# A change to a kernel

A Trainium2 kernel in raw Bass. Each change is traced through the code before it is run; then its result is given, and at the end why.

## The inputs

From the reference program:

~~~python
kernel_name = 'mk_sandwich_d2_jaxref_r8_966fe1'
~~~

The reference program's inputs, by name, type and shape:

~~~text
L0_attn_hidden_states: float32 [2, 512, 512]
L0_attn_W_in: float32 [2048, 512]
L0_attn_conv_w: float32 [1024, 4]
L0_attn_conv_b: float32 [1024]
L0_attn_W_x: float32 [64, 1024]
L0_attn_W_dt: float32 [1024, 32]
L0_attn_b_dt: float32 [1024]
L0_attn_A_log: float32 [1024, 16]
L0_attn_D: float32 [1024]
L0_attn_W_out: float32 [512, 1024]
L0_ffn_gate_qweight: int32 [64, 1376]
L0_ffn_gate_scales: float16 [4, 1376]
L0_ffn_gate_zeros: int32 [4, 172]
L0_ffn_up_qweight: int32 [64, 1376]
L0_ffn_up_scales: float16 [4, 1376]
L0_ffn_up_zeros: int32 [4, 172]
L0_ffn_down_qweight: int32 [172, 512]
L0_ffn_down_scales: float16 [11, 512]
L0_ffn_down_zeros: int32 [11, 64]
L1_attn_Wq: float32 [512, 16, 32]
L1_attn_bq: float32 [16, 32]
L1_attn_Wk: float32 [512, 16, 1]
L1_attn_bk: float32 [16, 1]
L1_attn_Wv: float32 [512, 16, 1]
L1_attn_bv: float32 [16, 1]
L1_ffn_gate_w: float32 [512, 8]
L1_ffn_up_w: float32 [512, 1024]
L1_ffn_down_w: float32 [1024, 512]
L1_ffn_fc1_w: float32 [512, 256]
L1_ffn_fc2_w: float32 [256, 512]
L1_ffn_expert_w: float32 [256, 256]
L1_ffn_ln_gamma: float32 [512]
L1_ffn_ln_beta: float32 [512]
~~~

## The kernel

This version passes the check below. Parts that the changes do not touch are left out, as marked.

~~~python
import numpy as np
import concourse.bass as bass
from concourse import mybir
from contextlib import ExitStack
F32 = mybir.dt.float32
F16 = mybir.dt.float16
F32R = mybir.dt.float32r
I32 = mybir.dt.int32
ALU = mybir.AluOpType
ACT = mybir.ActivationFunctionType
AX = mybir.AxisListType
P = 128
NB = 2
L = 512
NT = L // P
H = 512
# ... lines 17 to 23 left out
IC = -(-INTER // P)
# ... lines 25 to 41 left out
TINY = 1e-20
EPS = 1e-5
EPS16 = float(np.float16(1e-5))
EPS_RMS = 1e-6
# ... lines 46 to 52 stand in the diff
def on_pool(i):
    c, q = divmod(i, QP)
    if c in POOL_OWN:
        return q in POOL_OWN[c]
    return q in POOL_C[0 if c in POOL_MORE else 1 if c in POOL_LESS else c % 2]
# ... lines 58 to 61 left out
SIDE = {(0, 0): [("gate", 0, 1)], (0, 1): [("gate", 0, 2), ("gate", 0, 3)], (0, 2): [("gate", 0, 4), ("dt", 2)],
        (0, 3): [("gate", 0, 5), ("gate", 0, 6)], (1, 0): [("gate", 0, 7), ("tr", "ssm", 1, 0), ("tr", "ssm", 1, 1)],
        (1, 1): [("tr", "ssm", 1, 2), ("tr", "ssm", 1, 3), ("dt", 3)], (1, 2): [("x", 1, 0)], (1, 3): [("x", 1, 1)],
        (2, 0): [("cv", 1, 0)], (2, 1): [("x", 1, 2)], (2, 2): [("cv", 1, 1)], (2, 3): [("x", 1, 3), ("cv", 1, 2)],
        (3, 0): [("cv", 1, 3)], (3, 1): [("x", 1, 4)], (3, 2): [("x", 1, 5), ("cv", 1, 4)], (3, 3): [("cv", 1, 5)],
        (4, 0): [("x", 1, 6)], (4, 1): [("cv", 1, 6)], (4, 2): [("x", 1, 7)], (4, 3): [("dt", 7), ("cv", 1, 7)],
        (5, 0): [("gate", 1, 0)], (5, 1): [("gate", 1, 1)], (5, 2): [("ssm", 1)],
        (6, 0): [("ms", 1)], (6, 1): [("gate", 1, 2)], (6, 2): [("dt", 8)], (6, 3): [("gate", 1, 3)],
        (7, 1): [("gate", 1, 4)], (7, 2): [("gate", 1, 5)],
# ... lines 71 to 86 stand in the diff
    items = []
    if cc + 2 < NCH and s == 0 and ("dt", cc + 2) not in OWN_PLACE:
        items += [("dt", cc + 2)]
    return items + SIDE.get((cc, s), [])
def pair_of(item):
    for cc in range(NCH):
        for s in range(GN):
            if item in side_work(cc, s):
                return cc * QP + 2 * s
    return None
def pe_order():
    items = [("tr", "ssm", 0, t) for t in range(NT)] + [("x", 0, c) for c in range(DC)]
    items += [("dt", 0), ("dt", 1), ("gate", 0, 0)] + [("spread", k) for k in range(1, KH)]
    for cc in range(NCH):
        for s in range(GN):
            items += [item for item in side_work(cc, s) if item[0] != "cv"]
    items += [("out", 1, t) for t in range(NT)]
    for i in range(IC):
        items += [("g", 0, i), ("u", 0, i)]
# ... lines 106 to 118 stand in the diff
        for i in range(MI):
            items += [("up", b, i)]
            if b == 0 and i == 1:
                items += [("routed", 0, NT - 1)]
            if b == 0 and i == 1:
                items += [("tr", "att", 1, t) for t in range(NT)]
            if b == 0 and i == 2:
                items += [("qkv", 1)]
            if b == 0 and i == MI - 1:
                items += [("tr", "moe", 1, t) for t in range(NT)]
    return {item: n for n, item in enumerate(items)}
def ln_order():
    groups = [("ssm", 1), ("out", 0), ("ffn", 0), ("out", 1), ("ffn", 1)]
    for b in range(NB):
        groups += [("ffn16", b), ("att", b), ("atto", b), ("moe", b)]
# ... lines 134 to 138 left out
    groups += [("ssm", 0)]
    return {g: n for n, g in enumerate(groups)}
def build(nc, x_in, ident_in, meanmat_in, shift_in, shifts_in, w_in, conv_in, par_in, alog_in, wx_in, wdt_in,
# ... lines 142 to 144 left out
    LN = ln_order()
    NG = len(LN)
    XN = {}
    for item in WORK:
        if item[0] == "tr":
# ... lines 150 to 154 left out
    with ExitStack() as ctx:
# ... lines 156 to 168 left out
        mv = at("mv", 17, [NG, NT, 2])
        std = at("std", 18, [NG, NT])
        rstd = at("rstd", 18.5, [NG, NT])
# ... lines 172 to 180 left out
        asum = at("asum", 19, [NT])
        avar = at("avar", 19.03125, [NT])
        nmean = at("nmean", 19.0625, [NT])
        spare = at("spare", 185, [H])
        fnmr = at("fnmr", 26.9375, [NT])
        nmr1 = at("nmr1", 206.25, [NT])
        fnmr1 = at("fnmr1", 206.5, [NT])
# ... lines 188 to 218 left out
        ssm = at("ssm", 199, [L])
# ... lines 220 to 226 left out
        obuf = [at("obuf0", 195, [NT, H]), at("obuf1", 141, [NT, H])]
# ... lines 228 to 247 left out
        xnc = at("xnc", 149, [2, H])
# ... lines 249 to 261 left out
        xTa = [at("xTa0", 171, [KH, L]), at("xTa1", 97, [KH, L])]
# ... lines 263 to 270 left out
        for name, kb, kb_hi, shape in (("up", 43, 155, [KH, MI * P]), ("down", 59, 81, [MI, H]),
                                       ("wr", 131, 141, [KH, H]), ("gate", 21, 24.5, [KH, NE])):
# ... lines 273 to 294 left out
        psum = ctx.enter_context(nc.psum_tensor("psum", [P, 8, L], F32))
# ... lines 296 to 329 left out
        stats_ready = sem("stats_ready")
# ... lines 331 to 371 left out
        nmr_ready = sem("nmr_ready")
        snmr_ready = sem("snmr_ready")
        fnmr_ready = sem("fnmr_ready")
# ... lines 375 to 415 left out
        def wait_taken(eng, item):
            eng.wait_ge(taken_sem(item), ring(item)[1] + 1)
# ... lines 418 to 423 left out
        def _(sp_):
# ... lines 425 to 539 left out
            for h in range(KH):
                wait_taken(sp_, ("wr", h))
# ... lines 542 to 579 left out
        def _(pe):
# ... lines 581 to 584 left out
            def turn(layer, b, t, src):
                item = ("tr", layer, b, t)
                start(item)
                pe.wait_ge(xn_ready, XN[item[1:]] + 1)
                n = t if (layer, b) == ("ffn", 1) else XN[item[1:]] % 2
                for k in range(KH):
                    last = pe.transpose(bank(item)[:, k * P:(k + 1) * P], src[:, n, k * P:(k + 1) * P], ident[:])
                last.then_inc(work_ready, 1)
# ... lines 593 to 657 left out
            def wr_part(h):
                item = ("wr", h)
                start(item)
                for m in range(LAT):
                    wait_taken(pe, ("w1", m))
# ... lines 663 to 684 left out
            def qkv_part(b):
                pe.wait_ge(ld_att, 16 * 7)
                pe.wait_ge(wq_done, 2)
                for t in range(NT):
                    wait_taken(pe, ("tr", "att", b, t))
                start(("qkv", b))
                for t in range(NT):
                    last = product(("qkv", b), [(xTa[b][:, k, t * P:(t + 1) * P], wqkv[:, k, :]) for k in range(KH)],
# ... lines 693 to 699 left out
            for t in range(NT):
                turn("ssm", 0, t, xn)
                keep_clock(2 if t < NT - 1 else 6)
            for t in range(NT):
                wait_taken(pe, ("tr", "ssm", 0, t))
# ... lines 705 to 752 left out
            for cc in range(NCH):
                b, c = divmod(cc, DC)
                for s in range(GN):
                    for item in side_work(cc, s):
                        if item[0] == "dt":
                            dt_part(item[1])
                        if item[0] == "tr":
                            turn(*item[1:], xn)
# ... lines 761 to 764 left out
                        if item[0] == "w1":
                            w1_part(item[1])
                        if item[0] == "wr":
                            wr_part(item[1])
                        if item[0] == "x":
                            if item[2] == 0:
                                for t in range(NT):
                                    wait_taken(pe, ("tr", "ssm", 1, t))
                            x_part(*item[1:])
                        if item[0] == "cv":
                            conv_part(item[2])
                        if item[0] == "ssm":
# ... lines 777 to 806 left out
            for b in range(NB):
                for t in range(NT):
                    wait_taken(pe, ("tr", "ffn", b, t))
# ... lines 810 to 824 left out
                for i in range(IC):
# ... lines 826 to 828 left out
                    for j, name in enumerate("gu"):
                        item = (name, b, i)
                        start(item)
                        parts = []
                        for kk in range(KH):
                            w = slice((2 * kk + j) * P, (2 * kk + j + 1) * P)
# ... lines 835 to 852 stand in the diff
                return halves(w_hi[:, k, cols], w_lo[:, k, cols], v_hi, v_lo)
            def mw_ready(n, count):
                pe.wait_ge(mw_hi[n], count)
                pe.wait_ge(mw_lo[n], count)
            for b in range(NB):
                for t in range(NT):
                    wait_taken(pe, ("tr", "moe", b, t))
# ... lines 860 to 866 left out
                def routed(t):
# ... lines 868 to 871 left out
                    for k in range(KH):
                        parts += halves(xm_hi[b][:, k, tok], xm_lo[b][:, k, tok], moe_w["wr"][1][:, k, :],
                                        moe_w["wr"][2][:, k, :])
# ... lines 875 to 899 left out
                def moe_down_tile(t, first, last_i):
                    tok = slice(t * P, (t + 1) * P)
                    if first == 0:
                        pe.wait_ge(ym_done, t + 1)
                    for i in range(first, last_i + 1):
# ... lines 905 to 925 left out
                for i in range(MI):
# ... lines 927 to 936 left out
                    if b == 0 and i == 1:
                        for t in range(NT):
                            turn("att", 1, t, xnc)
                    if b == 0 and i == 2:
                        qkv_part(1)
                    if b == 0 and i == MI - 1:
                        for t in range(NT):
                            turn("moe", 1, t, xnc)
# ... lines 945 to 951 left out
        def _(dve):
            n_chain = [0]
            def link(ins):
                n_chain[0] += 1
                ins.then_inc(dve_chain, 1)
                dve.wait_ge(dve_chain, n_chain[0])
            def stats(group, tiles):
                n = LN[group]
                for j, tile in enumerate(tiles):
                    last = dve.bn_stats(bst[:, j, :], tile)
                link(last)
                for j in range(len(tiles)):
                    last = dve.bn_aggr(mv[:, n, j, :], bst[:, j, :])
                last.then_inc(stats_ready, 1)
                dve.wait_ge(stats_ready, n + 1)
            def inv_std(group, tiles):
                n = LN[group]
                dve.wait_ge(std_ready, n + 1)
            def mean_of(group, j):
                return mv[:, LN[group], j, 0:1]
            def rstd_of(group, j):
                return rstd[:, LN[group], j:j + 1]
            def x_tiles(b):
                return [x[:, b * NT + t, :] for t in range(NT)]
            def norm_tile(layer, b, t, dst):
                n = XN[(layer, b, t)]
                if n >= 2:
                    back = [k for k, v in XN.items() if v == n - 2][0]
                    wait_work(dve, ("tr",) + back)
                dve.tensor_scalar(dst[:, n % 2, :], x[:, b * NT + t, :], mean_of((layer, b), t),
                                  rstd_of((layer, b), t), ALU.subtract, ALU.mult).then_inc(xn_ready, 1)
            def conv(b, c):
# ... lines 984 to 986 left out
                for j in range(1, KCONV):
                    last = dve.scalar_tensor_tensor(a[:, j:], src[:, 0:L - j],
                                                    convw[:, c, KCONV - 1 - j:KCONV - j], a[:, j:],
                                                    ALU.mult, ALU.add)
# ... lines 991 to 996 left out
            def scan(i):
# ... lines 998 to 1007 left out
                dve.tensor_tensor_scan(h, a, dbu[:, i % DBS].rearrange("p e t -> p (e t)"), 0.0, ALU.mult, ALU.add)\
                    .then_inc(scan_done, 1)
            def times_c(i):
# ... lines 1011 to 1016 left out
                dve.tensor_tensor(hc[:, i % HCS], psum[:, two, :],
                                  bc[:, GN + n, :].unsqueeze(1).broadcast_to([P, 2, L]), ALU.mult)\
# ... lines 1019 to 1024 left out
            def take_y(cc):
# ... lines 1026 to 1028 left out
                dve.tensor_tensor(gated[b][:, c, :], gated[b][:, c, :], psum[:, Y_BANK, :], ALU.mult)\
                    .then_inc(y_taken, 1)
            def normed_ssm(b):
                dve.wait_ge(rr_ready, b + 1)
                root = bank(("ms", 1)) if b else psum[:, 1, :]
                dve.tensor_tensor(ssmn[0:64, :], ssm[0:64, :], root[0:64, :], ALU.mult).then_inc(ssmn_ready, 1)
# ... lines 1035 to 1042 left out
            def scaled(i):
# ... lines 1044 to 1047 left out
                dve.tensor_tensor(w32[i % SLOTS][:], z, sc, ALU.mult).then_inc(w32_done, 1)
# ... lines 1049 to 1053 left out
                dve.tensor_tensor(d_lo[:, i, :], w[:, 2 * KH * P:], d_hi[:, i, :], ALU.subtract).then_inc(wlo_d, 1)
            def low_turned(b, tiles=range(NT)):
                for t in tiles:
                    item = ("tr", "ffn", b, t)
                    cols = slice(t * P, (t + 1) * P)
# ... lines 1059 to 1066 stand in the diff
                    dve.tensor_tensor(xm_lo[b][:, :, cols], bank(item).rearrange("p (k t) -> p k t", k=KH),
                                      xm_hi[b][:, :, cols].bitcast(F32), ALU.subtract).then_inc(taken_sem(item), 1)
            dve.memset(epst[:, 0:1], EPS).then_inc(eps_ready, 1)
            dve.memset(epst[:, 1:2], EPS_RMS).then_inc(eps_ready, 1)
            def first_of(t):
                dve.wait_ge(ld_xt[t], 16)
                link(dve.bn_stats(bst[:, t, :], x[:, t, :]))
                dve.bn_aggr(mv[:, LN[("ssm", 0)], t, :], bst[:, t, :]).then_inc(first_stats, 1)
            def first_norm(t):
                dve.wait_ge(first_stats, t + 1)
                dve.wait_ge(first_std, t + 1)
                norm_tile("ssm", 0, t, xn)
# ... lines 1079 to 1086 left out
            for t in range(NT):
                item = ("tr", "ssm", 0, t)
# ... lines 1089 to 1107 left out
            def own_decay():
                flat = am4[:].rearrange("p k c n -> p (k c n)").rearrange("p (m j) -> p m j", j=SG)
                link(dve.tensor_tensor(flat,
                                       al4[:].rearrange("p k c n -> p (k c n)").rearrange("p (m j) -> p m j", j=SG),
                                       mask[:].unsqueeze(1).broadcast_to([P, KH * DC * GN, SG]), ALU.mult))
# ... lines 1113 to 1124 left out
            link(dve.tensor_copy(ssm[0:64, :], psum[0:64, 0, :]))
# ... lines 1126 to 1128 left out
            dve.tensor_scalar(aneg[:], aneg[:], -1.0, -TINY, ALU.mult, ALU.min).then_inc(a_ready, 1)
            dve.wait_ge(ld_x1, 16)
            stats(("ssm", 1), x_tiles(1))
            dt_sum(0)
            wait_taken(dve, ("dt", 0))
            dve.tensor_tensor(du_t[:], dt_t[:], u0[:, 0, :], ALU.mult).then_inc(du0_ready, 1)
# ... lines 1135 to 1138 left out
            dve.tensor_tensor(dbu[:, 0], psum[:, Y_BANK:Y_BANK + 2, :],
                              bc[:, 0, :].unsqueeze(1).broadcast_to([P, 2, L]), ALU.mult).then_inc(first_dbu, 1)
            dve.wait_ge(z_stored, 64)
            for i in range(NPAIR):
# ... lines 1143 to 1148 left out
                for k in range(2, NCH):
                    if i == pair_of(("dt", k)) + SUM_AT.get(k, 5):
                        dt_sum(k)
                if i == pair_of(("ms", 1)) + 2:
                    normed_ssm(1)
                for t in range(NT):
                    if i == pair_of(("tr", "ffn", 0, t)) + 3:
# ... lines 1156 to 1159 left out
            def ffn_times(b, i):
# ... lines 1161 to 1165 left out
                dve.tensor_tensor(it[:, k % 2, :], sg[:, k % 2, :], bank(("u", b, i)), ALU.mult)\
# ... lines 1167 to 1175 left out
            def ffn_stats16(b):
                dve.wait_ge(y16_done, NT * (b + 1))
                n = LN[("ffn16", b)]
# ... lines 1179 to 1181 left out
                for t in range(NT):
                    last = dve.bn_aggr(mv[:, n, t, :], bst[:, t, :])
                link(last)
                link(dve.tensor_copy(m16[:, b, :, :], mv[:, n, :, :]))
                dve.tensor_scalar(ve16[:, b, :, 0], m16[:, b, :, 1], EPS16, None, ALU.add).then_inc(stats_ready, 1)
            def ffn_inv16(b):
                n = LN[("ffn16", b)]
                dve.wait_ge(std_ready, n + 1)
                link(dve.reciprocal(rstd[:, n, :], ve16[:, b, :, 1]))
            def ffn_add16(b, t):
                n = LN[("ffn16", b)]
                link(dve.tensor_scalar(d16[:], y16[:, t, :], m16[:, b, t, 0:1], None, ALU.subtract))
                link(dve.tensor_scalar(n16[:], d16[:], rstd[:, n, t:t + 1], None, ALU.mult))
                link(dve.tensor_tensor(x[:, b * NT + t, :], x[:, b * NT + t, :], n16[:], ALU.add))
            full = [P, NT, DH, DH]
            def att_scores(b):
# ... lines 1198 to 1205 left out
                link(dve.tensor_tensor(sc[:], q_b, k_b, ALU.mult))
# ... lines 1207 to 1209 left out
            def att_values(b):
# ... lines 1211 to 1213 left out
                link(dve.tensor_tensor(sc[:], pr[:], v_b, ALU.mult))
                dve.tensor_reduce(num[:], sc[:], AX.X, ALU.add)
                link(dve.reciprocal(den[:], den[:]))
                link(dve.tensor_tensor(num[:], num[:], den[:], ALU.mult))
                stats(("atto", b), [num[:, t, :] for t in range(NT)])
            def att_add(b):
                group = ("atto", b)
                inv_std(group, NT)
                for t in range(NT):
                    last = dve.tensor_scalar(on[:, t, :], num[:, t, :], mean_of(group, t), rstd_of(group, t),
                                             ALU.subtract, ALU.mult)
# ... lines 1225 to 1229 left out
            def between(b, i):
# ... lines 1231 to 1236 left out
                if i == 2:
                    ffn_add16(b, 2)
                    ffn_add16(b, 3)
                    stats(("att", b), x_tiles(b))
                if i == 3:
                    inv_std(("att", b), NT)
                    norm_tile("att", b, 0, xnc)
                    norm_tile("att", b, 1, xnc)
                if i == 4:
                    norm_tile("att", b, 2, xnc)
                    norm_tile("att", b, 3, xnc)
# ... lines 1248 to 1253 left out
                if i == 8:
                    stats(("moe", b), x_tiles(b))
            def add_partial(t):
# ... lines 1257 to 1259 left out
                dve.tensor_tensor(obuf[1][:, t, :], bank(item), obuf[1][:, t, :], ALU.add)\
# ... lines 1261 to 1267 left out
            add_partial(3)
            unpack(2)
            low_weights(1)
            scaled(2)
            for i in range(IC):
                if i > TURN_FIRST:
                    low_turned(1, [i - TURN_FIRST - 1])
                ffn_times(0, i)
                if i == 0:
                    ffn_low(0, i)
                if i + 3 < IC:
# ... lines 1279 to 1296 stand in the diff
                    dve.scalar_tensor_tensor(fnmr1[:], mv[:, n, :, 0], -1.0, rstd[:, n, :], ALU.mult, ALU.mult)\
                        .then_inc(fnmr_ready, 1)
                if i + 2 < IC:
                    low_weights(i + 2)
                if i + 3 < IC:
# ... lines 1302 to 1307 stand in the diff
                    norm_tile("moe", 0, 3, xnc)
                ffn_low(1, i)
                if i == 0:
                    dve.wait_ge(ld_att, 16 * 7)
# ... lines 1312 to 1315 left out
                if i == 7:
                    between(0, 8)
                if i == 8:
                    inv_std(("moe", 0), NT)
# ... lines 1320 to 1326 stand in the diff
                for t in range(NT):
                    last = dve.max(top8[:, b, t, :], bank(item)[:, t * NE:(t + 1) * NE])
                last.then_inc(taken_sem(item), 1)
                wait_taken(dve, item)
# ... lines 1331 to 1338 left out
            def moe_sum(b, tiles=range(NT)):
                for t in tiles:
# ... lines 1341 to 1344 left out
                    dve.scalar_tensor_tensor(y, y, rw[:, b, t:t + 1], psum[:, t, :], ALU.mult, ALU.add)\
                        .then_inc(ym_done, 1)
                    dve.wait_ge(ym_done, NT * b + t + 1)
                    stats(("moei", b, t), [y])
            def moe_affine(b, tiles=range(NT)):
                for t in tiles:
                    y = rt[b][:, t, :]
                    group = ("moei", b, t)
                    link(dve.scalar_tensor_tensor(y, y, mean_of(group, 0), gam[:], ALU.subtract, ALU.mult))
                    inv_std(group, 1)
                    link(dve.scalar_tensor_tensor(y, y, rstd_of(group, 0), bet[:], ALU.mult, ALU.add))
                    stats(("moeo", b, t), [y])
            def moe_norm(b, tiles=range(NT)):
                for t in tiles:
                    y = rt[b][:, t, :]
                    group = ("moeo", b, t)
                    inv_std(group, 1)
                    dve.tensor_scalar(y, y, mean_of(group, 0), rstd_of(group, 0), ALU.subtract, ALU.mult)\
# ... lines 1363 to 1367 left out
            for i in range(MI):
# ... lines 1369 to 1374 left out
                if i == 6:
                    inv_std(("moe", 1), NT)
                    norm_tile("moe", 1, 0, xnc)
                    norm_tile("moe", 1, 1, xnc)
                if i == 7:
                    norm_tile("moe", 1, 2, xnc)
                    norm_tile("moe", 1, 3, xnc)
            low_moe(1)
# ... lines 1383 to 1392 left out
            def last_sum():
                y = rt[1][:, NT - 1, :]
                n = LN[("moei", 1, NT - 1)]
                wait_taken(dve, ("routed", 1, NT - 1))
                for h in range(2):
                    cols = slice(h * H // 2, (h + 1) * H // 2)
                    dve.wait_ge(last_half, h + 1)
                    link(dve.scalar_tensor_tensor(y[:, cols], y[:, cols], rw[:, 1, NT - 1:NT],
                                                  psum[:, NT - 1 + h, 0:H // 2], ALU.mult, ALU.add))
                    link(dve.bn_stats(bst[:, h, :], y[:, cols]))
                dve.bn_aggr(mv[:, n, 0, :], bst[:, 0:2, :]).then_inc(stats_ready, 1)
                dve.wait_ge(stats_ready, n + 1)
            def norm_add(t):
                y, xt = rt[1][:, t, :], x[:, NT + t, :]
                group = ("moeo", 1, t)
                inv_std(group, 1)
                dve.wait_ge(xs_done, t + 1)
                dve.scalar_tensor_tensor(xt, y, rstd_of(group, 0), xt, ALU.mult, ALU.add).then_inc(x_last, 1)
            def norm_add_last():
# ... lines 1412 to 1416 left out
                inv_std(group, 1)
                dve.scalar_tensor_tensor(xt, y, rstd_of(group, 0), xt, ALU.mult, ALU.add).then_inc(x_last, 1)
# ... lines 1419 to 1428 left out
        def _(act):
            n_chain = [0]
            def link(ins):
                n_chain[0] += 1
                ins.then_inc(act_chain, 1)
                act.wait_ge(act_chain, n_chain[0])
            def root(group, tiles):
                n = LN[group]
                act.wait_ge(stats_ready, n + 1)
                link(act.activation(std[:, n, 0:tiles], mv[:, n, 0:tiles, 1], ACT.Ln, bias=epst[:, 0:1]))
                act.activation(rstd[:, n, 0:tiles], std[:, n, 0:tiles], ACT.Exp, scale=-0.5)\
                    .then_inc(std_ready, 1)
            def root16(b):
                act.wait_ge(stats_ready, LN[("ffn16", b)] + 1)
                act.activation(ve16[:, b, :, 1], ve16[:, b, :, 0], ACT.Sqrt).then_inc(std_ready, 1)
            def take_turned(layer, b, t, dst):
                item = ("tr", layer, b, t)
                wait_work(act, item)
                act.copy(dst[:, :, t * P:(t + 1) * P], bank(item).rearrange("p (k t) -> p k t", k=KH))\
                    .then_inc(taken_sem(item), 1)
# ... lines 1449 to 1462 left out
            def conv_tap(b, c):
                item = ("x", b, c)
                wait_work(act, item)
                act.activation(u[b][:, c, :], bank(item), ACT.Identity, bias=par[:, 0, c:c + 1],
                               scale=convw[:, c, KCONV - 1:KCONV]).then_inc(conv_ready, 1)
            def take_x(c):
                item = ("x", 1, c)
                wait_work(act, item)
                act.copy(xs[c % 2][:], bank(item)).then_inc(xs_ready, 1)
            def conv_diagonals(c):
                wait_work(act, ("x", 1, 0))
                if c >= 2:
                    act.wait_ge(cv_ready, c - 1)
                for k in range(KCONV):
                    last = act.activation(cdiag[c % 2][:, k, :], ident[:], ACT.Identity, scale=convw[:, c, k:k + 1])
                last.then_inc(cdiag_ready, 1)
            def take_conv(c):
                item = ("x", 1, c)
                act.wait_ge(cv_ready, c + 1)
                act.activation(u1[:, c, :], bank(item), ACT.Identity, bias=par[:, 0, c:c + 1])\
# ... lines 1483 to 1486 left out
            def square(b):
# ... lines 1488 to 1490 left out
                else:
                    item = ("ssm", 1)
                    wait_work(act, item)
                    act.copy(ssm[0:64, :], bank(item)[0:64, :]).then_inc(sq_taken, 1)
# ... lines 1495 to 1548 left out
            def take_partial(t):
                item = ("part", t)
                wait_work(act, item)
                act.copy(obuf[1][:, t, :], bank(item)).then_inc(taken_sem(item), 1)
# ... lines 1553 to 1559 left out
            def norm_ssm(t):
                n = XN[("ssm", 1, t)]
                act.wait_ge(rep_stored, 32)
                back = [k for k, v in XN.items() if v == n - 2][0]
                wait_work(act, ("tr",) + back)
                act.wait_ge(snmr_ready, 1)
                act.activation(xn[:, n % 2, :], x[:, NT + t, :], ACT.Identity, bias=snmr[:, t:t + 1],
                               scale=rstd[:, LN[("ssm", 1)], t:t + 1]).then_inc(xn_ready, 1)
            def sums(t):
                act.wait_ge(out_done, t + 1)
                link(act.activation(spare[:], x[:, t, :], ACT.Identity, accum_out=asum[:, t:t + 1]))
            def less_mean():
                link(act.activation(nmean[:], asum[:], ACT.Copy, scale=-1.0 / H))
            def squares(group, t, tile):
                ins = act.activation(spare[:], tile, ACT.Square, bias=nmean[:, t:t + 1], accum_out=avar[:, t:t + 1])
                if t < NT - 1:
                    link(ins)
                else:
                    ins.then_inc(stats_ready, 1)
            def own_root(group, dst, done):
                n = LN[group]
                act.wait_ge(stats_ready, n + 1)
                link(act.activation(std[:, n, 0:NT], avar[:], ACT.Ln, bias=epst[:, 0:1], scale=1.0 / H))
                act.activation(rstd[:, n, 0:NT], std[:, n, 0:NT], ACT.Exp, scale=-0.5).then_inc(std_ready, 1)
                act.wait_ge(std_ready, n + 1)
                for t in range(NT):
                    ins = act.activation(dst[:, t:t + 1], nmean[:, t:t + 1], ACT.Copy, scale=rstd[:, n, t:t + 1])
                ins.then_inc(done, 1)
            def norm_ffn(t):
                n = XN[("ffn", 0, t)]
                back = [k for k, v in XN.items() if v == n - 2][0]
                wait_work(act, ("tr",) + back)
                act.wait_ge(fnmr_ready, 1)
                act.activation(xn[:, n % 2, :], x[:, t, :], ACT.Identity, bias=fnmr[:, t:t + 1],
                               scale=rstd[:, LN[("ffn", 0)], t:t + 1]).then_inc(xn_ready, 1)
            def norm_out(b, t):
                act.wait_ge(nmr_ready, b + 1)
                act.activation(obuf[b][:, t, :], obuf[b][:, t, :], ACT.Identity, bias=(nmr1 if b else nmr)[:, t:t + 1],
                               scale=rstd[:, LN[("out", b)], t:t + 1]).then_inc(on_ready, 1)
            def norm_ffn_last(t):
                act.wait_ge(fnmr_ready, 2)
                act.activation(obuf[1][:, t, :], x[:, NT + t, :], ACT.Identity, bias=fnmr1[:, t:t + 1],
                               scale=rstd[:, LN[("ffn", 1)], t:t + 1]).then_inc(xn_ready, 1)
            def high_turned(b, tiles=range(NT)):
                for t in tiles:
                    item = ("tr", "ffn", b, t)
# ... lines 1606 to 1608 left out
            act.preload_act_table_set(LOG_EXP)
            act.wait_ge(eps_ready, 2)
            def high_x(t):
                item = ("tr", "ssm", 0, t)
# ... lines 1613 to 1618 left out
            def first_root(t):
                n = LN[("ssm", 0)]
                act.wait_ge(first_stats, t + 1)
                link(act.activation(std[:, n, t:t + 1], mv[:, n, t, 1:2], ACT.Ln, bias=epst[:, 0:1]))
                act.activation(rstd[:, n, t:t + 1], std[:, n, t:t + 1], ACT.Exp, scale=-0.5).then_inc(first_std, 1)
# ... lines 1624 to 1635 left out
            act.preload_act_table_set(SILU)
# ... lines 1637 to 1644 left out
            act.preload_act_table_set(LOG_EXP)
# ... lines 1646 to 1671 left out
            def take_w1(m):
                item = ("w1", m)
# ... lines 1674 to 1676 left out
            def take_wr(h):
                item = ("wr", h)
# ... lines 1679 to 1690 left out
            for i in range(NPAIR):
# ... lines 1692 to 1706 left out
                if i in SILU_AT:
                    act.preload_act_table_set(LOG_EXP)
                if i == 3:
                    root(("ssm", 1), NT)
                if i == 4:
                    own_shift(("ssm", 1))
                if q == 4 and cc + 1 < NCH:
                    d_matrix(cc + 1)
                for k in range(2, NCH):
                    if i == pair_of(("dt", k)) + ABS_AT.get(k, 3):
                        sp_abs(k)
                    if i == pair_of(("dt", k)) + 4:
                        sp_exp(k)
                    if i == pair_of(("dt", k)) + LOG_AT.get(k, 5):
                        sp_log(k)
                for t in range(NT):
                    if i == pair_of(("tr", "ssm", 1, t)) + 4:
# ... lines 1724 to 1730 stand in the diff
                    if i == pair_of(("tr", "ffn", 0, t)) + 3:
                        high_turned(0, [t])
                    if i == pair_of(("part", t)) + 4:
                        take_partial(t)
# ... lines 1735 to 1741 stand in the diff
                        take_wr(h)
                for c in range(DC):
# ... lines 1744 to 1751 stand in the diff
                        keep_gate(0, c)
                if i == pair_of(("ssm", 1)) + 4:
                    square(1)
                if i == pair_of(("ms", 1)) + 3:
                    inv_rms(1)
                last = pair_of(("out", 0, NT - 1))
                if i == last + 4:
                    wait_taken(act, ("out", 0, NT - 1))
                    less_mean()
                    squares(("out", 0), 0, obuf[0][:, 0, :])
                    squares(("out", 0), 1, obuf[0][:, 1, :])
                if i == last + 5:
                    squares(("out", 0), 2, obuf[0][:, 2, :])
                    squares(("out", 0), 3, obuf[0][:, 3, :])
                if i == last + 6:
                    own_root(("out", 0), nmr, nmr_ready)
                if last + 13 <= i < last + 13 + NT:
                    sums(i - last - 13)
                if last + 17 <= i < last + 17 + NT:
                    t = i - last - 17
                    if t == 0:
                        less_mean()
                    squares(("ffn", 0), t, x[:, t, :])
                if i in (pair_of(("out", 0, NT - 1)) + 8, pair_of(("out", 0, NT - 1)) + 9):
                    first = 2 * (i - pair_of(("out", 0, NT - 1)) - 8)
                    for t in range(first, first + 2):
                        norm_out(0, t)
                if i == last + 21:
                    own_root(("ffn", 0), fnmr, fnmr_ready)
# ... lines 1781 to 1783 left out
                    act.wait_ge(q16_used, i - 1)
                act.copy(q16[i % 2][:], qw[i % SLOTS][:]).then_inc(q16_done, 1)
            def high_weights(i):
                w = w32[i % SLOTS]
# ... lines 1788 to 1795 stand in the diff
                        .then_inc(xmhi_done, 1)
            def high_moe_chunk(load_no, n, name, k):
                act.wait_ge(ld_moe[load_no], 16)
                w, w_hi, _ = moe_w[name]
# ... lines 1800 to 1806 left out
                act.activation(sg[:, k % 2, :], bank(item), ACT.Silu).then_inc(taken_sem(item), 1)
            def ffn_high(k):
                b, i = divmod(k, IC)
                wait_taken(act, ("u", b, i))
# ... lines 1811 to 1816 stand in the diff
                    act.copy(y16[:, t, :], psum[:, t, :]).then_inc(y16_done, 1)
            def att_exp(b):
                act.wait_ge(s_ready, b + 1)
                act.activation(pr[:], sc[:], ACT.Exp, scale=float(DH) ** -0.5).then_inc(p_ready, 1)
            act.wait_ge(exp_done, NPAIR)
            act.preload_act_table_set(SILU)
# ... lines 1823 to 1859 stand in the diff
                if b == 1:
                    if i == 0:
                        root16(0)
                    if i in (2, 5, 6, 8):
                        act.preload_act_table_set(LOG_EXP)
                    if i == 2:
                        root(("att", 0), NT)
                    if i == 5:
                        att_exp(0)
                    if i == 6:
                        root(("atto", 0), NT)
                    if i == 8:
                        root(("moe", 0), NT)
# ... lines 1873 to 1880 stand in the diff
                            high_moe_chunk(1, 2, "up", n)
            take16(1)
            def relu(b, i):
                k = b * MI + i
# ... lines 1885 to 1895 left out
            for b in range(NB):
# ... lines 1897 to 1902 left out
                for t in range(NT):
                    if b or t < NT - 1:
                        take_routed(t)
                    if b == 0 and t == 0:
                        root16(1)
                        act.preload_act_table_set(LOG_EXP)
                    if b and t < 2:
                        root(("moei", 0, 2 * t), 1)
                        root(("moei", 0, 2 * t + 1), 1)
# ... lines 1912 to 1914 left out
                for i in range(MI):
# ... lines 1916 to 1919 left out
                    if b == 0:
                        if i == 0:
                            root(("att", 1), NT)
                        if i == 1:
                            for t in range(NT):
                                take_turned("att", 1, t, xTa[1])
                        if i == 3:
                            att_exp(1)
                        if i == 4:
                            root(("atto", 1), NT)
                        if i == 6:
                            root(("moe", 1), NT)
                        if i == 7:
                            high_moe(1)
                    elif i == 1:
                        for t in range(NT):
                            root(("moeo", 0, t), 1)
            def shift_x(t):
                n = LN[("moeo", 1, t)]
                act.wait_ge(std_ready, n + 1)
                link(act.activation(std[:, n, 1:2], mv[:, n, 0, 0:1], ACT.Copy, scale=-1.0))
                link(act.activation(std[:, n, 2:3], std[:, n, 1:2], ACT.Copy, scale=rstd[:, n, 0:1]))
                act.activation(x[:, NT + t, :], x[:, NT + t, :], ACT.Identity, bias=std[:, n, 2:3])\
                    .then_inc(xs_done, 1)
            for t in range(NT):
                root(("moei", 1, t), 1)
                root(("moeo", 1, t), 1)
# ... lines 1947 to 1949 left out
        def _(pool):
            def dt_times_u(cc):
# ... lines 1952 to 1954 left out
                pool.tensor_tensor(du_t[:], dt_t[:], u[b][:, c, :], ALU.mult).then_inc(dut_ready, 1)
                pool.wait_ge(dut_ready, 2 * cc - 1)
                pool.memset(dt_t[:, 0:1], BIG).then_inc(dut_ready, 1)
            def times_b(i):
# ... lines 1959 to 1972 left out
                pool.tensor_tensor(dbu[:, i % DBS], rep_du[:, cc % 2, k:k + 2, :],
                                   bc[:, n, :].unsqueeze(1).broadcast_to([P, 2, L]), ALU.mult).then_inc(bmul_done, 1)
            def times_c(i):
# ... lines 1976 to 1979 left out
                pool.tensor_tensor(hc[:, i % HCS], hc[:, i % HCS],
                                   bc[:, GN + n, :].unsqueeze(1).broadcast_to([P, 2, L]), ALU.mult)\
# ... lines 1982 to 1986 left out
            for t in range(NT):
                wait_taken(pool, ("tr", "ssm", 0, t))
# ... lines 1989 to 1995 left out
            pool.tensor_tensor(du1[:], dt1_log[:], u0[:, 1, :], ALU.mult).then_inc(dut_ready, 1)
# ... lines 1997 to 2000 left out
            for i in range(NPAIR):
# ... lines 2002 to 2006 left out
                for k in range(2, NCH):
                    if i == pair_of(("dt", k)) + SUM_AT.get(k, 5) + 1:
                        dt_times_u(k)
                t = i - pair_of(("out", 0, NT - 1)) - 9
                if 0 <= t < NT:
                    pool.wait_ge(on_ready, t + 1)
                    pool.tensor_tensor(x[:, t, :], x[:, t, :], obuf[0][:, t, :], ALU.add).then_inc(out_done, 1)
            for t in range(NT):
                pool.wait_ge(on_ready, NT + t + 1)
                pool.tensor_tensor(x[:, NT + t, :], x[:, NT + t, :], obuf[1][:, t, :], ALU.add).then_inc(out_done, 1)
# ... lines 2017 to 2021 left out
            def add_out(b, tiles):
                for t in tiles:
# ... lines 2024 to 2032 left out
            for k in range(KH):
                low_moe_chunk(1, "wr", k)
# ... lines 2035 to 2038 left out
            for b in range(NB):
                for i in range(MI):
# ... lines 2041 to 2044 left out
                    pool.tensor_tensor(h2[:, k % 2, :], h1[:, k % 2, :], h1[:, k % 2, :], ALU.mult)\
# ... lines 2046 to 2116 left out
~~~

## The check

Each version is built for the chip and then run in the instruction-level simulator with its race detector on. The run must end, and the outputs must be finite and agree with the reference within bounds. A version can fail by a data race, a semaphore race, a deadlock, NaN or inf, wrong values, a read of memory that it has not written, or a refusal by the build. The simulator fills memory that was never written with NaN and refuses most reads of bytes that still belong to an earlier tile.

## Change 1, to the kernel above

~~~diff
--- before.py
+++ after.py
@@ -46,7 +46,7 @@
 LOG_EXP = "natural_log_exp_and_others"
 SILU = "silu_and_others"
 POOL_C = ((1, 4, 6), (2, 5))
-POOL_MORE = (1,)
+POOL_MORE = ()
 POOL_LESS = (0, DC + 2)
 POOL_OWN = {DC - 1: (3, 5)}
 SILU_AT = (QP - 1, 3 * QP, 4 * QP, 5 * QP + 4, 7 * QP + 7, 9 * QP)
@@ -71,16 +71,17 @@
         (7, 3): [("gate", 1, 6)], (8, 0): [("gate", 1, 7)], (8, 1): [("out", 0, 0)], (8, 3): [("out", 0, 1)],
         (9, 1): [("out", 0, 2)], (9, 3): [("out", 0, 3)],
         (10, 1): [("ft", 0)], (10, 2): [("ft", 1)], (11, 1): [("w1", 0)], (11, 2): [("w1", 1)],
-        (11, 3): [("wr", 0)], (12, 1): [("wr", 1)], (12, 2): [("wr", 2)], (12, 3): [("wr", 3)],
+        (12, 0): [("wr", 0)], (12, 1): [("wr", 1)], (12, 2): [("wr", 2)], (12, 3): [("wr", 3)],
         (13, 0): [("tr", "ffn", 0, 0)], (13, 1): [("tr", "ffn", 0, 1)], (13, 3): [("tr", "ffn", 0, 2)],
         (14, 0): [("tr", "ffn", 0, 3)],
         (14, 1): [("part", 0)], (14, 2): [("part", 1)], (14, 3): [("part", 2)], (15, 1): [("part", 3)]}
 def parts_of(t):
     return DC - 1 if t == NT - 1 else DC - 2
 TURN_FIRST = IC - NT
+TURN_BEHIND = {4: "att", 9: "moe"}
 SSM_EARLY = 3
 OWN_PLACE = [item for items in SIDE.values() for item in items if item[0] == "dt"]
-ABS_AT = {2: 4, 3: 4, 7: 4}
+ABS_AT = {2: 4, 3: 4, 7: 4, 9: 4}
 LOG_AT = {}
 SUM_AT = {2: 4, 3: 4, 6: 4, 8: 4}
 def side_work(cc, s):
@@ -106,13 +107,14 @@
         if i >= TURN_FIRST:
             items += [("tr", "ffn", 1, i - TURN_FIRST)]
     for i in range(IC):
-        items += [("g", 1, i), ("u", 1, i)]
-        if i == 4:
-            items += [("tr", "att", 0, t) for t in range(NT)]
+        items += [("g", 1, i)]
+        if i - 1 in TURN_BEHIND:
+            items += [("tr", TURN_BEHIND[i - 1], 0, t) for t in range(2, NT)]
+        items += [("u", 1, i)]
+        if i in TURN_BEHIND:
+            items += [("tr", TURN_BEHIND[i], 0, t) for t in range(2)]
         if i == 5:
             items += [("qkv", 0)]
-        if i == 9:
-            items += [("tr", "moe", 0, t) for t in range(NT)]
     for b in range(NB):
         items += [("lt", b), ("routed", b, 0), ("logits", b)]
         items += [("routed", b, t) for t in range(1, NT if b else NT - 1)]
@@ -835,18 +837,18 @@
                             parts += halves(gu_hi[:, i, w], gu_lo[:, i, w], xf_hi[b][:, kk, :],
                                             xf_lo[b][:, kk, :])
                         product(item, parts).then_inc(work_ready, 1)
+                        if b == 1 and j == 0 and i - 1 in TURN_BEHIND:
+                            for t in range(2, NT):
+                                turn(TURN_BEHIND[i - 1], 0, t, xnc)
                     if i >= 1:
                         down(i - 1)
                     if b == 0 and i >= TURN_FIRST:
                         turn("ffn", 1, i - TURN_FIRST, obuf[1])
-                    if b == 1 and i == 4:
-                        for t in range(NT):
-                            turn("att", 0, t, xnc)
+                    if b == 1 and i in TURN_BEHIND:
+                        for t in range(2):
+                            turn(TURN_BEHIND[i], 0, t, xnc)
                     if b == 1 and i == 5:
                         qkv_part(0)
-                    if b == 1 and i == 9:
-                        for t in range(NT):
-                            turn("moe", 0, t, xnc)
                 down(IC - 1)
             def w_halves(name, k, cols, v_hi, v_lo):
                 _, w_hi, w_lo = moe_w[name]
@@ -1059,8 +1061,8 @@
                     dve.wait_ge(xhi_done, NT * b + t + 1)
                     dve.tensor_tensor(xf_lo[b][:, :, cols], bank(item).rearrange("p (k t) -> p k t", k=KH),
                                       xf_hi[b][:, :, cols], ALU.subtract).then_inc(taken_sem(item), 1)
-            def low_moe(b):
-                for t in range(NT):
+            def low_moe(b, tiles=range(NT)):
+                for t in tiles:
                     item = ("tr", "moe", b, t)
                     cols = slice(t * P, (t + 1) * P)
                     dve.wait_ge(xmhi_done, NT * b + t + 1)
@@ -1279,18 +1281,10 @@
                     unpack(i + 3)
                 if i:
                     ffn_low(0, i)
-                if i == 1:
-                    for t in range(NT):
-                        wait_taken(dve, ("out", 1, t))
-                    stats(("out", 1), [obuf[1][:, t, :] for t in range(NT)])
                 if i == 5:
                     dve.wait_ge(out_done, NB * NT)
+                    dve.wait_ge(stats_ready, LN[("ffn", 1)])
                     stats(("ffn", 1), x_tiles(1))
-                if i == 2:
-                    inv_std(("out", 1), NT)
-                    n = LN[("out", 1)]
-                    dve.scalar_tensor_tensor(nmr1[:], mv[:, n, :, 0], -1.0, rstd[:, n, :], ALU.mult, ALU.mult)\
-                        .then_inc(nmr_ready, 1)
                 if i == 6:
                     inv_std(("ffn", 1), NT)
                     n = LN[("ffn", 1)]
@@ -1302,6 +1296,8 @@
                     scaled(i + 3)
             low_turned(1, [NT - 1])
             for i in range(IC):
+                if i == IC - 1:
+                    low_moe(0, [2, 3])
                 ffn_times(1, i)
                 if i == 9:
                     norm_tile("moe", 0, 2, xnc)
@@ -1320,7 +1316,7 @@
                     norm_tile("moe", 0, 0, xnc)
                     norm_tile("moe", 0, 1, xnc)
                 if i == 9:
-                    low_moe(0)
+                    low_moe(0, [0, 1])
             def route(b):
                 item = ("logits", b)
                 wait_work(dve, item)
@@ -1724,7 +1720,7 @@
                         take_turned("ssm", 1, t, xT)
                     if i == pair_of(("out", 0, t)) + 4:
                         take_out(t)
-                    if i == pair_of(("tr", "ssm", 1, 0)) + (4 if t >= 2 else -2):
+                    if i == pair_of(("tr", "ssm", 1, 0)) + (4 if t >= 2 else -3):
                         norm_ssm(t)
                     if i == pair_of(("tr", "ffn", 0, t)) - 1:
                         norm_ffn(t)
@@ -1735,7 +1731,7 @@
                 for k in range(LAT):
                     if i == pair_of(("ft", k)) + 3:
                         take_fc1t(k)
-                    if i == pair_of(("w1", k)) + 3:
+                    if i == pair_of(("w1", k)) + 4:
                         take_w1(k)
                 for h in range(KH):
                     if i == pair_of(("wr", h)) + 3:
@@ -1744,8 +1740,11 @@
                     if i == pair_of(("cv", 1, c)) + (4 if c in (2, 4) else 3):
                         take_conv(c)
                     if i == pair_of(("x", 1, c)) + (3 if c else 4):
+                        if c < 2:
+                            conv_diagonals(c)
+                        take_x(c)
+                    if c >= 2 and i == pair_of(("cv", 1, c - 2)) + (6 if c in (4, 6) else 5):
                         conv_diagonals(c)
-                        take_x(c)
                     if i == pair_of(("gate", 1, c)) + (4 if c else 5):
                         keep_gate(1, c)
                     if c and i == pair_of(("gate", 0, c)) + (4 if c in (1, 3, 4, 6, 7) else 3):
@@ -1788,8 +1787,8 @@
                 act.wait_ge(w32_done, i + 1)
                 act.copy(gu_hi[:, i, :], w[:, 0:2 * KH * P]).then_inc(whi_done, 1)
                 act.copy(d_hi[:, i, :], w[:, 2 * KH * P:]).then_inc(whi_done, 1)
-            def high_moe(b):
-                for t in range(NT):
+            def high_moe(b, tiles=range(NT)):
+                for t in tiles:
                     item = ("tr", "moe", b, t)
                     wait_work(act, item)
                     act.copy(xm_hi[b][:, :, t * P:(t + 1) * P], bank(item).rearrange("p (k t) -> p k t", k=KH))\
@@ -1811,6 +1810,9 @@
                 if k >= 2:
                     act.wait_ge(ffn_used, k - 1)
                 act.copy(it_hi[:, k % 2, :], it[:, k % 2, :]).then_inc(ithi_done, 1)
+            def sums_out(t):
+                wait_taken(act, ("out", 1, t))
+                link(act.activation(spare[:], obuf[1][:, t, :], ACT.Identity, accum_out=asum[:, t:t + 1]))
             def take16(b):
                 act.wait_ge(ffn_used, IC * (b + 1))
                 for t in range(NT):
@@ -1823,37 +1825,56 @@
             whole(0)
             whole(1)
             high_weights(0)
+            sums_out(0)
+            sums_out(1)
             high_weights(1)
+            sums_out(2)
+            sums_out(3)
             whole(2)
             for k in range(NB * IC):
                 b, i = divmod(k, IC)
                 if TURN_FIRST < k < IC:
                     high_turned(1, [k - TURN_FIRST - 1])
                 ffn_silu(k)
+                if k == 0:
+                    less_mean()
+                    for t in range(3):
+                        squares(("out", 1), t, obuf[1][:, t, :])
+                if k == 1:
+                    act.preload_act_table_set(LOG_EXP)
+                    own_root(("out", 1), nmr1, nmr_ready)
+                    act.preload_act_table_set(SILU)
+                if k in (2, 3):
+                    for t in range(2 * k - 4, 2 * k - 2):
+                        norm_out(1, t)
+                if k == TURN_FIRST - 1:
+                    norm_ffn_last(0)
+                    norm_ffn_last(1)
+                if b == 1 and i == 5:
+                    take_turned("att", 0, 2, xTa[0])
+                    take_turned("att", 0, 3, xTa[0])
+                if b == 1 and i == 10:
+                    high_moe(0, [2, 3])
                 ffn_high(k)
                 if k + 2 < IC:
                     high_weights(k + 2)
+                if k == 0:
+                    squares(("out", 1), 3, obuf[1][:, 3, :])
                 if k + 3 < IC:
                     whole(k + 3)
                 if k == IC - 1:
                     high_turned(1, [NT - 1])
                     take16(0)
                 if b == 1 and i == 4:
-                    for t in range(NT):
-                        take_turned("att", 0, t, xTa[0])
-                if k == 1:
-                    act.preload_act_table_set(LOG_EXP)
-                    root(("out", 1), NT)
-                if k in (2, 3):
-                    for t in range(2 * k - 4, 2 * k - 2):
-                        norm_out(1, t)
+                    take_turned("att", 0, 0, xTa[0])
+                    take_turned("att", 0, 1, xTa[0])
                 if k == 5:
                     act.preload_act_table_set(LOG_EXP)
                     root(("ffn", 1), NT)
-                if k in (TURN_FIRST - 1, TURN_FIRST):
-                    first = 2 * (k - TURN_FIRST + 1)
-                    for t in range(first, first + 2):
-                        norm_ffn_last(t)
+                    act.preload_act_table_set(SILU)
+                if k == TURN_FIRST:
+                    norm_ffn_last(2)
+                    norm_ffn_last(3)
                 if k == IC:
                     act.wait_ge(ld_att, 16 * 7)
                     act.copy(moe_w["gate"][1][:], moe_w["gate"][0][:]).then_inc(mw_hi[0], 1)
@@ -1873,8 +1894,10 @@
                     if i in (3, 4):
                         high_moe_chunk(0, 1, "wr", 2 * (i - 3))
                         high_moe_chunk(0, 1, "wr", 2 * (i - 3) + 1)
+                    if i in (2, 6, 8):
+                        act.preload_act_table_set(SILU)
                     if i == 9:
-                        high_moe(0)
+                        high_moe(0, [0, 1])
                         high_moe_chunk(1, 2, "up", 0)
                     if i == 10:
                         for n in range(1, KH):
~~~

### Trace

1. The hunks in order.
- Constants: `POOL_MORE` becomes empty, which moves `times_c` pairs between Pool and DVE (`hc`).
- `SIDE`: `("wr",0)` moves from (11,3) to (12,0). `TURN_BEHIND = {4:"att", 9:"moe"}` is new, and `ABS_AT[9]=4`.
- `pe_order`: att/moe turns of batch 0 are split, two after `u` of i=4/9 and two between `g` and `u` of i=5/10. This alters PSUM ring places.
- PE loop: the same split.
- `low_moe` takes `tiles`.
- DVE FFN loop: `stats(("out",1))` and its `nmr1` are removed, and `wait_ge(stats_ready, LN[("ffn",1)])` is added.
- DVE batch 1: `low_moe(0,[2,3])` at the top of i=IC-1, `[0,1]` at i=9.
- ACT pair loop: `norm_ssm`, `take_w1` and `conv_diagonals` shift.
- `high_moe` takes `tiles`; `sums_out` is new (`spare`, `asum`).
- ACT FFN loop: `sums_out`, `less_mean`, `squares`, `own_root(("out",1), nmr1, nmr_ready)`; `norm_out(1,·)` and the first two `norm_ffn_last` move ahead of `ffn_high(k)`; turned-tile copies are split; table preloads are added.

2. Statistics semaphore. `ln_order` gives ssm1=0, out0=1, ffn0=2, out1=3, ffn1=4. ACT's `squares(("out",1),3,…)` increments `stats_ready` from 3 to 4, and `own_root` waits for 4. Can the DVE increment for ffn1 come first and satisfy that wait? No: DVE now holds `dve.wait_ge(stats_ready, LN[("ffn", 1)])`, which is 4, before its own `stats`. It then raises the count to 5. `std_ready` goes 3 to 4 in `own_root` and to 5 in `root(("ffn",1))`, both on ACT. The order holds.

3. `nmr_ready`. The removed DVE block incremented it to 2. `own_root(("out",1), nmr1, nmr_ready)` does so at k=1, and `norm_out(1,t)` waits `b + 1` = 2 at k=2 and 3. The producer is earlier on the same queue and `done` is attached to the last `nmr1` copy. That closes.

4. `asum`, `nmean`, `avar`. `sums_out(t)` is linked. `less_mean` runs at k=0 after all four and is linked. `squares` 0..2 are linked, square 3 carries `stats_ready`, and `own_root` waits for it. All three buffers are read only after a wait. `spare` sits at 185 KiB for 2 KiB; which FFN-phase buffers share that range stands in omitted lines, so nothing is concluded.

5. `sums_out` inputs. It waits `("out",1,t)` taken. `add_partial(3)` stands ahead of `unpack(2)` and `low_weights(1)` on DVE, and ACT reaches `sums_out(3)` after `high_weights(1)`. The visible DVE sequence needs only that high copy for `low_weights(1)`, and `add_partial(3)` precedes it. No cycle shows here. The places of tiles 0 to 2 are omitted.

6. Split turns and the value of IC. PE at i=10 issues `g`, then turns moe 2 and 3, then `u`. ACT takes them at literal i=10 between `ffn_silu` and `ffn_high`; DVE takes them at `i == IC - 1` before `ffn_times`. These agree as ring order, g then turned tiles then u, if IC-1 = 10. INTER is on an omitted line, so IC=11 is inferred from printed evidence. Then `TURN_FIRST` = 11 − 4 = 7.

7. DVE/ACT exchange over one FFN trip, k=1 as a sample. ACT: `ffn_silu(1)` fills `sg`. DVE: `ffn_times(0,1)` writes `it`. ACT: `ffn_high(1)` waits `wait_taken(act, ("u",0,1))`, copies `it` to `it_hi` and increments `ithi_done`. DVE: `ffn_low(0,1)` follows. Does `ffn_low(0,i)` handle the same i? It is called once for each i of `range(IC)`, with no trailing call after the loop, so the low part of item i is made in trip i. A low part is the value less its high copy, as `xf_lo` is formed by `ALU.subtract` of `xf_hi`; so it needs `ffn_high(i)`. Its body is omitted, but that dependence is what the calls imply. At k=1 ACT's inserted `own_root` waits `stats_ready` 4, met by ACT's own square. No cycle.

8. k=2 and 3. `norm_out(1,…)` before `ffn_high` waits `nmr_ready` 2, already raised. Pool then adds into `x` and raises `out_done` to 8. DVE at i=5 waits for 8 after `ffn_low(0,5)`, and ACT has issued the four `norm_out` by k=3. `root(("ffn",1))` is still after `ffn_high(5)`, so DVE can pass `ffn_low(0,5)`, make the statistics, and feed it. That closes.

9. k=6, which is `TURN_FIRST - 1`. The new ACT order is `ffn_silu(6)`, `norm_ffn_last(0)`, `norm_ffn_last(1)`, `ffn_high(6)`. `norm_ffn_last` begins `act.wait_ge(fnmr_ready, 2)`. Who raises it to 2? The first increment is `own_root(("ffn",0), fnmr, fnmr_ready)`. The second is on DVE, under `if i == 6`: `scalar_tensor_tensor(fnmr1[:], …).then_inc(fnmr_ready, 1)`. In the DVE body that stands after `if i: ffn_low(0, i)`.

10. Is there a way round? DVE i=6: `ffn_times(0,6)` can run, since `ffn_silu(6)` is ahead of the wait. `unpack(9)` reaches for weights. Then `ffn_low(0,6)` needs `it_hi` of k=6, the increment of `ithi_done` to 7. That comes from `ffn_high(6)`, which sits behind `norm_ffn_last(0)` on ACT. ACT waits for `fnmr_ready` 2, which sits behind `ffn_low(0,6)` on DVE. The Trainium skill's PSUM page states that ScalarE and VectorE queues are strict FIFO, so neither side can overtake. Before the change `norm_ffn_last` stood after `ffn_high(k)`, which let DVE go on. The cycle holds on every schedule.

11. Would another IC rescue it? With IC=12 the test would be k=7, and `fnmr_ready` 2 from DVE i=6 would already be reachable. Step 6's ring order points to 11. This is the main remaining doubt.

12. Batch-1 turns. `take_turned("att",0,2)` and tile 3 run after `ffn_silu` at i=5; PE issues those turns after `g(5)` and before `u(5)`. `xnc` slots 0/1 are rewritten by `norm_tile` 2, 3 only after `wait_work` on the turn two earlier, and the turns of tiles 0, 1 are issued at i=4 on PE. `qkv_part(0)` waits for all four taken, and ACT takes 2 and 3 before `ffn_high` at i=5. No cycle there.

13. ACT pair loop. `conv_diagonals(c)` for c≥2 waits `cv_ready` c−1 and is now placed five or six pairs after `("cv",1,c-2)`, so its product has been issued. `cdiag[c % 2]` is reused behind that wait. For c = 2 and 3 `take_x(c)` no longer stands behind it. `wr` at (12,0) follows `w1` at (11,2), and `take_w1` at +4 lands before `take_wr(0)`. The first gives pair 11·QP+8, the second 12·QP+3 with the second slot's offset, where QP is 2·GN = 8. The w1 copy at 96 precedes or meets 99. That closes.

14. Weighing. The semaphore renumbering is sound. The fault met first is the circular wait at k=6 between ACT's `fnmr_ready` wait and DVE's `ffn_low(0,6)`. It is certain once IC is 11 and the low part reads the high copy. The forecast is a hang.

Verdict before the run: it deadlocks (chance of passing: 10 in 100).

### Result

The version deadlocked.

~~~text
DeadlockException: Deadlock detected!
simulate(): machine quiescent with 43 timeline(s) still parked — deadlock:
  core 0 I-1999: parked on SemWait { wait: SyncWait { sync_type: semaphore, id: 220, ant_name: Some("itlo_done"), wait_mode: sem_ge_imm, wait_value: Some(7), wait_reg: None }, receive_overhead_ns: 29 }
  core 0 I-4463: parked on SemWait { wait: SyncWait { sync_type: semaphore, id: 219, ant_name: Some("ithi_done"), wait_mode: sem_ge_imm, wait_value: Some(7), wait_reg: None }, receive_overhead_ns: 11 }
  core 0 I-579: parked on SemWait { wait: SyncWait { sync_type: semaphore, id: 223, ant_name: Some("wq_done"), wait_mode: sem_ge_imm, wait_value: Some(2), wait_reg: None }, receive_overhead_ns: 0 }
  core 0 I-6165: parked on SemWait { wait: SyncWait { sync_type: semaphore, id: 208, ant_name: Some("fnmr_ready"), wait_mode: sem_ge_imm, wait_value: Some(2), wait_reg: None }, receive_overhead_ns: 8 }
~~~

## Trying a fix

Steps 9 and 10 found this cycle. ACT's `norm_ffn_last(0)` is the wait for `fnmr_ready` 2; `ithi_done` 7 is likely DVE's `ffn_low(0,6)`, and `itlo_done` 7 PE's `down(6)`. Four of 43 waits are printed. DVE must make `fnmr1` before `ffn_low`, keeping the new ACT order.

~~~diff
--- before.py
+++ after.py
@@ -1280,4 +1280,9 @@
                 if i + 3 < IC:
                     unpack(i + 3)
+                if i == 6:
+                    inv_std(("ffn", 1), NT)
+                    n = LN[("ffn", 1)]
+                    dve.scalar_tensor_tensor(fnmr1[:], mv[:, n, :, 0], -1.0, rstd[:, n, :], ALU.mult, ALU.mult)\
+                        .then_inc(fnmr_ready, 1)
                 if i:
                     ffn_low(0, i)
@@ -1286,9 +1291,4 @@
                     dve.wait_ge(stats_ready, LN[("ffn", 1)])
                     stats(("ffn", 1), x_tiles(1))
-                if i == 6:
-                    inv_std(("ffn", 1), NT)
-                    n = LN[("ffn", 1)]
-                    dve.scalar_tensor_tensor(fnmr1[:], mv[:, n, :, 0], -1.0, rstd[:, n, :], ALU.mult, ALU.mult)\
-                        .then_inc(fnmr_ready, 1)
                 if i + 2 < IC:
                     low_weights(i + 2)
~~~

At i=6 the moved block needs only `std_ready` 5, which ACT raises in trip 5, from statistics that DVE made in trip 5. `fnmr_ready` then reaches 2 without `ithi_done` 7. `unpack(9)` still stands ahead, but the DVE wait in the message lies past it. No count changes. The remaining risk is a hidden fault: `spare` sharing bytes with FFN buffers, or the split turns in batch 1. A pass is likelier than not. Chance of passing: 77 in 100.

The patched version passed the check.

The pass confirms that the seventh `ithi_done` was held up only by the cycle of steps 9 and 10, and that no second fault lay behind it in the simulator; the patched version was not run on a chip. The patch cures the fault and gives up no part of the change: `fnmr1` is made before `ffn_low(0, 6)` instead of after it. Placing `norm_ffn_last(0)` and `norm_ffn_last(1)` behind `ffn_high(k)` again would also mend it, at the price of the new ACT order.

## Why change 1 failed

The deciding rule is the code's wait order, together with the PSUM page's statement that ScalarE and VectorE queues are strict FIFO: two in-order queues stop for good when each waits for an increment that stands behind the other's wait. What protected these lines before the change was the place of `norm_ffn_last`, behind the high copy of its own trip. A chip would hang as well, by that page; not run.

The trace in hindsight. Steps 9 and 10 decided it, and they hold. Step 6 inferred IC = 11 from a ring order, and step 7 inferred what the left-out body of `ffn_low` waits for. The parked waits, with the pass of the patched version, bear out both: six high copies were done when ACT stopped in `norm_ffn_last`, so the stop came in trip 6 and `TURN_FIRST` is 7. That also closes the doubt of step 11. Step 5 left `add_partial` for tiles 0 to 2 open, and step 4 left `spare` open. The pass of the patched version supports both for the simulator only. Step 13 took QP = 8 from unprinted lines.

To carry over. When a call that begins with a wait is moved ahead of a producer on one in-order queue, find the awaited increment on the other queue and check that nothing before it waits, directly or by way of a further queue, for that producer or for anything else that now stands behind the moved wait.
